# A change to a kernel

A Trainium2 kernel in raw Bass for eight cores. Each change is traced through the code before it is run; then its result is given, and at the end why.

## The inputs

The reference program's inputs, by name, type and shape, before any split over the cores:

~~~text
dense_ctx: float32 [1024, 16]
ids: int32 [1024, 32]
tbl_0: float32 [125000, 64]
tbl_1: float32 [1000, 64]
tbl_2: float32 [125000, 64]
tbl_3: float32 [12500, 64]
tbl_4: float32 [125000, 64]
tbl_5: float32 [12500, 64]
tbl_6: float32 [1250, 64]
tbl_7: float32 [1000, 64]
tbl_8: float32 [12500, 64]
tbl_9: float32 [1000, 64]
tbl_10: float32 [12500, 64]
tbl_11: float32 [1000, 64]
tbl_12: float32 [12500, 64]
tbl_13: float32 [1250, 64]
tbl_14: float32 [1250, 64]
tbl_15: float32 [12500, 64]
tbl_16: float32 [12500, 64]
tbl_17: float32 [1000, 64]
tbl_18: float32 [12500, 64]
tbl_19: float32 [1250, 64]
tbl_20: float32 [1250, 64]
tbl_21: float32 [1000, 64]
tbl_22: float32 [1250, 64]
tbl_23: float32 [1250, 64]
tbl_24: float32 [1250, 64]
tbl_25: float32 [1250, 64]
tbl_26: float32 [1000, 64]
tbl_27: float32 [1000, 64]
tbl_28: float32 [1000, 64]
tbl_29: float32 [1000, 64]
tbl_30: float32 [1000, 64]
tbl_31: float32 [1000, 64]
W_top1: float32 [512, 512]
b_top1: float32 [512]
W_top2: float32 [512, 256]
b_top2: float32 [256]
W_top3: float32 [256, 1]
L0_rec_W: float32 [496, 64, 64]
~~~

## The kernel

This version passes the check below.

~~~python
from contextlib import ExitStack
import concourse.bass as bass
from concourse import mybir
FP32 = mybir.dt.float32
INT32 = mybir.dt.int32
ALU = mybir.AluOpType
ACT = mybir.ActivationFunctionType
AXIS = mybir.AxisListType
CORES = 8
BATCH, FIELDS, DIM, DENSE = 1024, 32, 64, 16
HID1, HID2 = 512, 256
PART = 128
ROWS = BATCH // CORES
PAIRS = FIELDS * (FIELDS - 1) // 2
FEATURES = PAIRS + DENSE
KT = FEATURES // PART
O1 = HID1 // PART
BANK = 512
BANK_PAIRS = BANK // DIM
STEP_PAIRS = 2 * BANK_PAIRS
assert ROWS == PART and FEATURES == KT * PART
RING = 3
PROD_RING = 6
ACT_SHARE = 5
ACT_SHARE_ALONE = 7
W_CHUNK = 8
FOLD_FROM = 22
WARM_UP = 20
SUM_LAG = 2
W_AHEAD = 2
TURN_BANKS = 2
GATHER_BOUND = 6
TURN_AHEAD = 2
Z_LAG = 6
def pair_row(i, j):
    return i * (2 * FIELDS - i - 1) // 2 + j - i - 1
def plan():
    halves, steps = ([], []), []
    for i in reversed(range(FIELDS - 1)):
        ends = list(range(i + 1, FIELDS, STEP_PAIRS)) + [FIELDS]
        if i == 0:
            ends.insert(-1, ends[-2] + BANK_PAIRS)
        for j, end in zip(ends, ends[1:]):
            chunks = []
            for c in range(j, end, BANK_PAIRS):
                half = 1 if i == 0 and j == ends[-3] else i % 2
                count = min(BANK_PAIRS, end - c)
                chunks.append((half, len(halves[half]), count))
                halves[half].extend(pair_row(i, c + k) for k in range(count))
            steps.append((i, j, end - j, chunks))
    assert len(halves[0]) == len(halves[1]) == PAIRS // 2
    return halves, steps
HALVES, STEPS = plan()
HALF_PAIRS = PAIRS // 2
NSTEPS = len(STEPS)
def first_step(i):
    return next(s for s, step in enumerate(STEPS) if step[0] == i)
def last_step_of_tile(k):
    return max(s for s, (i, j, n, _) in enumerate(STEPS)
               if pair_row(i, j) < PART * (k + 1) and pair_row(i, j) + n > PART * k)
def act_pairs(s):
    return STEPS[s][2] * (ACT_SHARE if folds(s) else ACT_SHARE_ALONE) // STEP_PAIRS
def folds(s):
    return FOLD_FROM <= s < NSTEPS - 2
def w_loads():
    loads = []
    for at in range(0, HALF_PAIRS, W_CHUNK):
        end = min(at + W_CHUNK, HALF_PAIRS)
        need = min(s for s, step in enumerate(STEPS) for _, first, count in step[3]
                   if first < end and first + count > at)
        loads.append((need, "w", at, end))
    return sorted(loads) + [(NSTEPS, "w1", k, k + 1) for k in reversed(range(KT))]
W_LOADS = w_loads()
def load_of(what, place):
    return next(n for n, (_, kind, first, end) in enumerate(W_LOADS) if kind == what and first <= place < end)
def transposes():
    uses = []
    for m in reversed(range(FIELDS // 2)):
        if m == FIELDS // 2 - 1:
            at = 0
        elif m >= FIELDS // 2 - GATHER_BOUND:
            at = first_step(2 * m + 1)
        else:
            at = first_step(2 * m + 1) - TURN_AHEAD
        uses.append((at, "x", m))
    uses += [(last_step_of_tile(k) + Z_LAG, "z", k) for k in range(1, KT)]
    uses.append((NSTEPS, "z", 0))
    return sorted(uses, key=lambda u: u[0])
TRANSPOSES = transposes()
FIELD_USE = {m: u for u, (_, what, m) in enumerate(TRANSPOSES) if what == "x"}
TILE_USE = {k: u for u, (_, what, k) in enumerate(TRANSPOSES) if what == "z"}
def build(nc, ids, dense, tables, W, W_top1, b_top1, W_top2, b_top2, W_top3, y):
    with ExitStack() as ctx:
        def sb(name, shape, dt=FP32):
            return ctx.enter_context(nc.sbuf_tensor(name, shape, dt))
        def ps(name, shape):
            return ctx.enter_context(nc.psum_tensor(name, shape, FP32))
        def sem(name):
            return ctx.enter_context(nc.semaphore(name))
        ids_sb = sb("ids_sb", [PART, FIELDS], INT32)
        rows = sb("rows", [PART, FIELDS, DIM])
        x_stat = sb("x_stat", [PART, FIELDS + 1, ROWS])
        w = sb("w", [PART, HALF_PAIRS * DIM])
        prod = sb("prod", [PART, PROD_RING, STEP_PAIRS, DIM])
        z = sb("z", [PART, FEATURES])
        zT = sb("zT", [PART, KT, ROWS])
        h1T = sb("h1T", [PART, O1, ROWS])
        w1 = sb("w1", [PART, KT, HID1])
        w2 = sb("w2", [PART, O1, HID2])
        w3_all = sb("w3_all", [PART, HID2])
        b1 = sb("b1", [PART, O1])
        b2_row = sb("b2_row", [1, HID2])
        ones = sb("ones", [1, ROWS])
        ident = sb("ident", [PART, PART])
        y_terms = sb("y_terms", [PART, HID2])
        y_sb = sb("y_sb", [PART, 1])
        left = ps("left", [PART, RING, STEP_PAIRS, DIM])
        turned = ps("turned", [PART, TURN_BANKS, BANK // ROWS, ROWS])
        h1_slot, h2_slot = NSTEPS % RING, (NSTEPS + 1) % RING
        h1_acc = left[:, h1_slot, :, :].rearrange("p (h n) e -> p h (n e)", h=2)
        h2_acc = left[:, h2_slot, 0:HID2 // DIM, :].rearrange("p n e -> p (n e)")
        ids_in = sem("ids_in")
        fields_in = [sem(f"fields_in{m}") for m in range(FIELDS // 2)]
        loads_in = [sem(f"loads_in{n}") for n in range(len(W_LOADS))]
        dense_in, b1_in, b2_in, w3_in = sem("dense_in"), sem("b1_in"), sem("b2_in"), sem("w3_in")
        w2_in, folded = sem("w2_in"), sem("folded")
        ident_zeroed, ident_made = sem("ident_zeroed"), sem("ident_made")
        x_zeroed, ones_made = sem("x_zeroed"), sem("ones_made")
        turned_ready, turned_copied = sem("turned_ready"), sem("turned_copied")
        left_ready, prod_ready = sem("left_ready"), sem("prod_ready")
        act_summed, dve_summed = sem("act_summed"), sem("dve_summed")
        h1_ready, h1_relu, h2_ready = sem("h1_ready"), sem("h1_relu"), sem("h2_ready")
        y_ready, y_out = sem("y_ready"), sem("y_out")
        ACT_STEPS = [s for s in range(NSTEPS) if act_pairs(s)]
        def act_sums(s):
            return sum(t <= s for t in ACT_STEPS)
        block = ctx.enter_context(nc.Block())
        @block.sync
        def _(sp):
            sp.dma_start(ids_sb[:, :], ids).then_inc(ids_in, 16)
            for n, (_, what, first, end) in enumerate(W_LOADS):
                if n >= W_AHEAD:
                    sp.wait_ge(loads_in[n - W_AHEAD], 16)
                if what == "w":
                    cols = slice(DIM * first, DIM * end)
                    sp.dma_start(w[:, cols], W[:, cols]).then_inc(loads_in[n], 16)
                else:
                    sp.dma_start(w1[:, first, :], W_top1[PART * first:PART * end, :]).then_inc(loads_in[n], 16)
            sp.dma_start(w2[:, :, :], W_top2.rearrange("(k p) n -> p k n", p=PART)).then_inc(w2_in, 16)
            sp.wait_ge(y_ready, 1)
            sp.dma_start(y, y_sb[:, :]).then_inc(y_out, 16)
            sp.wait_ge(y_out, 16)
        @block.gpsimd
        def _(pool):
            nc.gpsimd.memset(ident[:, :], 0.0).then_inc(ident_zeroed, 1)
            pool.wait_ge(ident_zeroed, 1)
            nc.gpsimd.affine_select(out=ident[:, :], in_=ident[:, :], compare_op=ALU.not_equal, fill=1.0,
                                    base=0, pattern=[[-1, PART]], channel_multiplier=1).then_inc(ident_made, 1)
            pool.wait_ge(ids_in, 16)
            for f in reversed(range(FIELDS)):
                nc.gpsimd.indirect_dma_start(
                    rows[:, f, :], None, tables[f][:, :],
                    bass.IndirectOffsetOnAxis(ap=ids_sb[:, f:f + 1], axis=0),
                ).then_inc(fields_in[f // 2], 16)
            for m in range(FIELDS // 2):
                pool.wait_ge(fields_in[m], 32)
            for s in range(NSTEPS):
                if folds(s):
                    pool.wait_ge(prod_ready, s + 1)
                    terms = prod[:, s % PROD_RING, act_pairs(s):STEPS[s][2], :]
                    nc.gpsimd.tensor_tensor(terms[:, :, 0:DIM // 2], terms[:, :, 0:DIM // 2],
                                            terms[:, :, DIM // 2:DIM], ALU.add).then_inc(folded, 1)
        @block.tensor
        def _(pe):
            def free_bank(u):
                if u >= TURN_BANKS:
                    pe.wait_ge(turned_copied, u - TURN_BANKS + 1)
            def turn_fields(m, u):
                pe.wait_ge(fields_in[m], 32)
                free_bank(u)
                nc.tensor.transpose(turned[:, u % TURN_BANKS, 0, :],
                                    rows[:, 2 * m:2 * m + 2, :].rearrange("p f d -> p (f d)"),
                                    ident[:, :]).then_inc(turned_ready, 1)
            def turn_tile(k, u):
                s = last_step_of_tile(k)
                pe.wait_ge(act_summed, act_sums(s))
                pe.wait_ge(dve_summed, s + 1)
                if k == KT - 1:
                    pe.wait_ge(dense_in, 16)
                free_bank(u)
                nc.tensor.transpose(turned[:, u % TURN_BANKS, 0, :], z[:, PART * k:PART * k + PART], ident[:, :]).then_inc(turned_ready, 1)
            def add_tile(k):
                pe.wait_ge(turned_copied, TILE_USE[k] + 1)
                pe.wait_ge(loads_in[load_of("w1", k)], 16)
                for o in range(O1):
                    at = ROWS * (o % 2)
                    last = nc.tensor.matmul(h1_acc[:, o // 2, at:at + ROWS], w1[:, k, PART * o:PART * o + PART],
                                            zT[:, k, :], start=(k == KT - 1 and o % 2 == 0), stop=(k == 0), skip_group_check=True)
                    if k == 0 and o % 2:
                        last.then_inc(h1_ready, 1)
            pe.wait_ge(ident_made, 1)
            loads_seen = set()
            for _ in range(WARM_UP):
                nc.tensor.matmul(left[:, 0, 0:2, :].rearrange("p n e -> p (n e)"), ident[:, :], ident[:, :],
                                 start=True, stop=True)
            pe.wait_ge(x_zeroed, 1)
            for s, (i, j, pairs, chunks) in enumerate(STEPS):
                if s >= RING:
                    pe.wait_ge(prod_ready, s - RING + 1)
                for u, (at, what, which) in enumerate(TRANSPOSES):
                    if at == s:
                        (turn_fields if what == "x" else turn_tile)(which, u)
                if s == first_step(i):
                    pe.wait_ge(turned_copied, FIELD_USE[i // 2] + 1)
                for c, (half, first, count) in enumerate(chunks):
                    for n in sorted({load_of("w", first), load_of("w", first + count - 1)} - loads_seen):
                        pe.wait_ge(loads_in[n], 16)
                        loads_seen.add(n)
                    last = nc.tensor.matmul(
                        left[:, s % RING, BANK_PAIRS * c:BANK_PAIRS * c + count, :].rearrange("p n e -> p (n e)"),
                        x_stat[:, i if half == i % 2 else FIELDS, :], w[:, DIM * first:DIM * (first + count)],
                        start=True, stop=True)
                last.then_inc(left_ready, 1)
            pe.wait_ge(prod_ready, NSTEPS - RING + 1)
            for k in reversed(range(1, KT)):
                add_tile(k)
            turn_tile(0, TILE_USE[0])
            pe.wait_ge(ones_made, 1)
            pe.wait_ge(b2_in, 16)
            pe.wait_ge(prod_ready, NSTEPS - RING + 2)
            nc.tensor.matmul(h2_acc, ones[:, :], b2_row[:, :], start=True, stop=False)
            add_tile(0)
            pe.wait_ge(w2_in, 16)
            for k in range(O1):
                pe.wait_ge(h1_relu, k + 1)
                last = nc.tensor.matmul(h2_acc, h1T[:, k, :], w2[:, k, :], start=False, stop=(k == O1 - 1))
            last.then_inc(h2_ready, 1)
        @block.vector
        def _(dve):
            nc.vector.memset(ones[:, :], 1.0).then_inc(ones_made, 1)
            nc.vector.memset(x_stat[:, :, :], 0.0).then_inc(x_zeroed, 1)
            def sum_rest(s):
                i, j, pairs, _ = STEPS[s]
                a = act_pairs(s)
                dve.wait_ge(prod_ready, s + 1)
                col = pair_row(i, j)
                if folds(s):
                    dve.wait_ge(folded, s - FOLD_FROM + 1)
                nc.vector.tensor_reduce(z[:, col + a:col + pairs],
                                        prod[:, s % PROD_RING, a:pairs, 0:DIM // 2 if folds(s) else DIM],
                                        AXIS.X, ALU.add).then_inc(dve_summed, 1)
            for s, (i, j, pairs, chunks) in enumerate(STEPS):
                dve.wait_ge(left_ready, s + 1)
                if s >= PROD_RING:
                    dve.wait_ge(dve_summed, s - PROD_RING + 1)
                    if act_sums(s - PROD_RING):
                        dve.wait_ge(act_summed, act_sums(s - PROD_RING))
                nc.vector.tensor_tensor(prod[:, s % PROD_RING, 0:pairs, :], left[:, s % RING, 0:pairs, :],
                                        rows[:, j:j + pairs, :], ALU.mult).then_inc(prod_ready, 1)
                if s >= SUM_LAG:
                    sum_rest(s - SUM_LAG)
            for s in range(NSTEPS - SUM_LAG, NSTEPS):
                sum_rest(s)
            dve.wait_ge(w3_in, 16)
            dve.wait_ge(h2_ready, 1)
            nc.vector.scalar_tensor_tensor(y_terms[:, :], h2_acc, 0.0, w3_all[:, :], ALU.max, ALU.mult,
                                           accum_out=y_sb[:, :]).then_inc(y_ready, 1)
        @block.scalar
        def _(act):
            act.dma_start(b1[:, :], b_top1).then_inc(b1_in, 16)
            act.dma_start(z[:, PAIRS:FEATURES], dense).then_inc(dense_in, 16)
            act.dma_start(b2_row[:, :], b_top2.rearrange("(a n) -> a n", a=1)).then_inc(b2_in, 16)
            act.dma_start(w3_all[:, :], W_top3.rearrange("n a -> a n").broadcast_to([PART, HID2])).then_inc(w3_in, 16)
            def copy_turned(u):
                at, what, which = TRANSPOSES[u]
                act.wait_ge(turned_ready, u + 1)
                if what == "z":
                    nc.scalar.copy(zT[:, which, :], turned[:, u % TURN_BANKS, 0, :]).then_inc(turned_copied, 1)
                    return
                even, odd = slice(0, DIM), slice(DIM, PART)
                copies = [(even, 2 * which, even)]
                if which < FIELDS // 2 - 1:
                    copies.append((odd, 2 * which + 1, odd))
                if which == 0:
                    copies.append((odd, FIELDS, even))
                for to, place, source in copies:
                    last = nc.scalar.copy(x_stat[to, place, :], turned[source, u % TURN_BANKS, 0, :])
                last.then_inc(turned_copied, 1)
            def sum_first(s):
                i, j, pairs, _ = STEPS[s]
                act.wait_ge(prod_ready, s + 1)
                col = pair_row(i, j)
                for k in range(act_pairs(s)):
                    terms = prod[:, s % PROD_RING, k, :]
                    last = nc.scalar.activation(terms, terms, ACT.Copy, accum_out=z[:, col + k:col + k + 1])
                last.then_inc(act_summed, 1)
            done = 0
            for s in range(NSTEPS):
                while done < len(TRANSPOSES) and TRANSPOSES[done][0] <= s + 2 and TRANSPOSES[done][0] < NSTEPS:
                    copy_turned(done)
                    done += 1
                if act_pairs(s):
                    sum_first(s)
            copy_turned(TILE_USE[0])
            act.wait_ge(b1_in, 16)
            for o in range(O1):
                if o % 2 == 0:
                    act.wait_ge(h1_ready, o // 2 + 1)
                at = ROWS * (o % 2)
                nc.scalar.activation(h1T[:, o, :], h1_acc[:, o // 2, at:at + ROWS], ACT.Relu,
                                     bias=b1[:, o:o + 1]).then_inc(h1_relu, 1)
def kernel(**inputs):
    import numpy as np
    import concourse.bacc as bacc
    from concourse.bass_utils import run_bass_kernel_spmd
    nc = bacc.Bacc("TRN2", target_bir_lowering=False, num_devices=CORES)
    W = np.asarray(inputs["L0_rec_W"])
    weights = {"W": np.ascontiguousarray(np.concatenate(
        [W[half].transpose(1, 0, 2).reshape(DIM, HALF_PAIRS * DIM) for half in HALVES]))}
    weights["b_top1"] = np.ascontiguousarray(np.asarray(inputs["b_top1"]).reshape(O1, PART).T)
    for name in [f"tbl_{f}" for f in range(FIELDS)] + ["W_top1", "W_top2", "b_top2", "W_top3"]:
        weights[name] = np.ascontiguousarray(inputs[name])
    batch = {name: np.asarray(inputs[name]) for name in ("ids", "dense_ctx")}
    in_maps = [{**{f"in_{n}": a for n, a in weights.items()},
                **{f"in_{n}": np.ascontiguousarray(a[ROWS * c:ROWS * (c + 1)]) for n, a in batch.items()}}
               for c in range(CORES)]
    ap = {name: nc.dram_tensor(name, a.shape, mybir.dt.from_np(a.dtype), kind="ExternalInput").ap()
          for name, a in in_maps[0].items()}
    y = nc.dram_tensor("out_y", (ROWS, 1), FP32, kind="ExternalOutput").ap()
    build(nc, ap["in_ids"], ap["in_dense_ctx"], [ap[f"in_tbl_{f}"] for f in range(FIELDS)], ap["in_W"],
          ap["in_W_top1"], ap["in_b_top1"], ap["in_W_top2"], ap["in_b_top2"], ap["in_W_top3"], y)
    r = run_bass_kernel_spmd(nc, in_maps, core_ids=list(range(CORES)))
    return np.concatenate([r.results[c]["out_y"] for c in range(CORES)])
~~~

## The check

Each version is built for the chip and then run in the instruction-level simulator with its race detector on. The run must end, and the outputs must be finite and agree with the reference within bounds. A version can fail by a data race, a semaphore race, a deadlock, NaN or inf, wrong values, a read of memory that it has not written, or a refusal by the build. The simulator fills memory that was never written with NaN and refuses most reads of bytes that still belong to an earlier tile.

## Change 1, to the kernel above

~~~diff
--- before.py
+++ after.py
@@ -15,75 +15,90 @@
 FEATURES = PAIRS + DENSE
 KT = FEATURES // PART
 O1 = HID1 // PART
+O2 = HID2 // PART
 BANK = 512
 BANK_PAIRS = BANK // DIM
-STEP_PAIRS = 2 * BANK_PAIRS
+BLOCKS = FIELDS // 2
 assert ROWS == PART and FEATURES == KT * PART
 RING = 3
-PROD_RING = 6
-ACT_SHARE = 5
-ACT_SHARE_ALONE = 7
-W_CHUNK = 8
-FOLD_FROM = 22
+PROD_RING = 8
 WARM_UP = 20
-SUM_LAG = 2
-W_AHEAD = 2
+MOVED_BLOCK = 8
+FOLD_BLOCK = 4
+ACT_SHARE = {False: 3, True: 3}
+SUM_LAG = {False: 1, True: 3}
+W_FIRST, W_CHUNK = (6, 14, 22, 22), 23
 TURN_BANKS = 2
 GATHER_BOUND = 6
 TURN_AHEAD = 2
 Z_LAG = 6
 def pair_row(i, j):
     return i * (2 * FIELDS - i - 1) // 2 + j - i - 1
+class Step:
+    def __init__(self, block, j, count, pieces, banks, fields):
+        self.block, self.j, self.count, self.pieces, self.banks, self.fields = block, j, count, pieces, banks, fields
+        self.near = fields is not None
+        self.fold = not self.near and block <= FOLD_BLOCK and not (block == 0 and j + 2 * BANK_PAIRS > FIELDS)
+        self.act = count if self.near else min(count, ACT_SHARE[self.fold] if count > 2 else count // 2)
+        self.places = []
+    def column(self, bank, k):
+        if self.near:
+            i = self.fields[k] - 1
+            return pair_row(i, i + 1)
+        return pair_row(2 * self.block + bank, self.j) + k
+    def columns(self):
+        return [self.column(b, k) for b in range(self.banks) for k in range(self.count)]
+def near_step(block, blocks):
+    fields = [2 * m + 1 for m in sorted(blocks)]
+    return Step(block, None, len(fields), [(0, 0, f - 1, f, 1) for f in fields], 1, fields)
 def plan():
-    halves, steps = ([], []), []
-    for i in reversed(range(FIELDS - 1)):
-        ends = list(range(i + 1, FIELDS, STEP_PAIRS)) + [FIELDS]
-        if i == 0:
-            ends.insert(-1, ends[-2] + BANK_PAIRS)
-        for j, end in zip(ends, ends[1:]):
-            chunks = []
-            for c in range(j, end, BANK_PAIRS):
-                half = 1 if i == 0 and j == ends[-3] else i % 2
-                count = min(BANK_PAIRS, end - c)
-                chunks.append((half, len(halves[half]), count))
-                halves[half].extend(pair_row(i, c + k) for k in range(count))
-            steps.append((i, j, end - j, chunks))
+    steps = []
+    for m in reversed(range(BLOCKS)):
+        if m == 0:
+            steps.append(near_step(0, (0, 1)))
+        for n, j in enumerate(range(2 * m + 2, FIELDS, BANK_PAIRS)):
+            count = min(BANK_PAIRS, FIELDS - j)
+            half = 1 if m == MOVED_BLOCK and n == 0 else 0
+            steps.append(Step(m, j, count, [(0, half, 2 * m, j, count), (1, 1, 2 * m + 1, j, count)], 2, None))
+        if m == MOVED_BLOCK:
+            steps.append(near_step(m, range(MOVED_BLOCK, BLOCKS)))
+        if m == 2:
+            steps.append(near_step(m, range(2, MOVED_BLOCK)))
+    halves = ([], [])
+    for step in steps:
+        for bank, half, i, j, count in step.pieces:
+            step.places.append(len(halves[half]))
+            halves[half].extend(pair_row(i, j + k) for k in range(count))
     assert len(halves[0]) == len(halves[1]) == PAIRS // 2
+    assert sorted(halves[0] + halves[1]) == list(range(PAIRS))
     return halves, steps
 HALVES, STEPS = plan()
 HALF_PAIRS = PAIRS // 2
 NSTEPS = len(STEPS)
-def first_step(i):
-    return next(s for s, step in enumerate(STEPS) if step[0] == i)
+FOLDS = [s for s, step in enumerate(STEPS) if step.fold]
+DVE_SUMS = [s for s, step in enumerate(STEPS) if step.act < step.count]
+def first_step(m):
+    return next(s for s, step in enumerate(STEPS) if step.block == m)
 def last_step_of_tile(k):
-    return max(s for s, (i, j, n, _) in enumerate(STEPS)
-               if pair_row(i, j) < PART * (k + 1) and pair_row(i, j) + n > PART * k)
-def act_pairs(s):
-    return STEPS[s][2] * (ACT_SHARE if folds(s) else ACT_SHARE_ALONE) // STEP_PAIRS
-def folds(s):
-    return FOLD_FROM <= s < NSTEPS - 2
+    return max(s for s, step in enumerate(STEPS) if any(PART * k <= c < PART * (k + 1) for c in step.columns()))
 def w_loads():
-    loads = []
-    for at in range(0, HALF_PAIRS, W_CHUNK):
-        end = min(at + W_CHUNK, HALF_PAIRS)
-        need = min(s for s, step in enumerate(STEPS) for _, first, count in step[3]
-                   if first < end and first + count > at)
-        loads.append((need, "w", at, end))
-    return sorted(loads) + [(NSTEPS, "w1", k, k + 1) for k in reversed(range(KT))]
+    ends, at = [], 0
+    for n in W_FIRST:
+        at += n
+        ends.append(at)
+    while at < HALF_PAIRS:
+        at = min(at + W_CHUNK, HALF_PAIRS)
+        ends.append(at)
+    return list(zip([0] + ends, ends))
 W_LOADS = w_loads()
-def load_of(what, place):
-    return next(n for n, (_, kind, first, end) in enumerate(W_LOADS) if kind == what and first <= place < end)
+def load_of(place):
+    return next(n for n, (first, end) in enumerate(W_LOADS) if first <= place < end)
 def transposes():
-    uses = []
-    for m in reversed(range(FIELDS // 2)):
-        if m == FIELDS // 2 - 1:
-            at = 0
-        elif m >= FIELDS // 2 - GATHER_BOUND:
-            at = first_step(2 * m + 1)
-        else:
-            at = first_step(2 * m + 1) - TURN_AHEAD
-        uses.append((at, "x", m))
-    uses += [(last_step_of_tile(k) + Z_LAG, "z", k) for k in range(1, KT)]
+    uses = [(0, "x", BLOCKS - 1)]
+    for m in reversed(range(BLOCKS - 1)):
+        at = first_step(m)
+        uses.append((at if m >= BLOCKS - GATHER_BOUND else at - TURN_AHEAD, "x", m))
+    uses += [(min(last_step_of_tile(k) + Z_LAG, NSTEPS), "z", k) for k in range(1, KT)]
     uses.append((NSTEPS, "z", 0))
     return sorted(uses, key=lambda u: u[0])
 TRANSPOSES = transposes()
@@ -99,56 +114,53 @@
             return ctx.enter_context(nc.semaphore(name))
         ids_sb = sb("ids_sb", [PART, FIELDS], INT32)
         rows = sb("rows", [PART, FIELDS, DIM])
-        x_stat = sb("x_stat", [PART, FIELDS + 1, ROWS])
+        x_stat = sb("x_stat", [PART, BLOCKS, ROWS])
+        x_moved = sb("x_moved", [PART, ROWS])
         w = sb("w", [PART, HALF_PAIRS * DIM])
-        prod = sb("prod", [PART, PROD_RING, STEP_PAIRS, DIM])
+        prod = sb("prod", [PART, PROD_RING, 2, BANK_PAIRS, DIM])
         z = sb("z", [PART, FEATURES])
         zT = sb("zT", [PART, KT, ROWS])
         h1T = sb("h1T", [PART, O1, ROWS])
+        h2T = sb("h2T", [PART, O2, ROWS])
         w1 = sb("w1", [PART, KT, HID1])
         w2 = sb("w2", [PART, O1, HID2])
-        w3_all = sb("w3_all", [PART, HID2])
+        w3 = sb("w3", [PART, O2])
         b1 = sb("b1", [PART, O1])
-        b2_row = sb("b2_row", [1, HID2])
-        ones = sb("ones", [1, ROWS])
+        b2 = sb("b2", [PART, O2])
         ident = sb("ident", [PART, PART])
-        y_terms = sb("y_terms", [PART, HID2])
-        y_sb = sb("y_sb", [PART, 1])
-        left = ps("left", [PART, RING, STEP_PAIRS, DIM])
+        y_sb = sb("y_sb", [1, ROWS])
+        left = ps("left", [PART, RING, 2, BANK_PAIRS, DIM])
         turned = ps("turned", [PART, TURN_BANKS, BANK // ROWS, ROWS])
         h1_slot, h2_slot = NSTEPS % RING, (NSTEPS + 1) % RING
-        h1_acc = left[:, h1_slot, :, :].rearrange("p (h n) e -> p h (n e)", h=2)
-        h2_acc = left[:, h2_slot, 0:HID2 // DIM, :].rearrange("p n e -> p (n e)")
+        h1_acc = left[:, h1_slot, :, :, :].rearrange("p h n e -> p h (n e)")
+        h2_acc = left[:, h2_slot, :, :, :].rearrange("p h n e -> p h (n e)")
+        y_bank = TILE_USE[0] % TURN_BANKS
+        y_acc = turned[0:1, 1 - y_bank, 0, :]
         ids_in = sem("ids_in")
-        fields_in = [sem(f"fields_in{m}") for m in range(FIELDS // 2)]
-        loads_in = [sem(f"loads_in{n}") for n in range(len(W_LOADS))]
-        dense_in, b1_in, b2_in, w3_in = sem("dense_in"), sem("b1_in"), sem("b2_in"), sem("w3_in")
-        w2_in, folded = sem("w2_in"), sem("folded")
+        fields_in = [sem(f"fields_in{m}") for m in range(BLOCKS)]
+        w_in = [sem(f"w_in{n}") for n in range(len(W_LOADS))]
+        w1_in, w2_in, w3_in = sem("w1_in"), sem("w2_in"), sem("w3_in")
+        dense_in, b1_in, b2_in = sem("dense_in"), sem("b1_in"), sem("b2_in")
         ident_zeroed, ident_made = sem("ident_zeroed"), sem("ident_made")
-        x_zeroed, ones_made = sem("x_zeroed"), sem("ones_made")
         turned_ready, turned_copied = sem("turned_ready"), sem("turned_copied")
-        left_ready, prod_ready = sem("left_ready"), sem("prod_ready")
+        left_ready, prod_ready, folded = sem("left_ready"), sem("prod_ready"), sem("folded")
         act_summed, dve_summed = sem("act_summed"), sem("dve_summed")
         h1_ready, h1_relu, h2_ready = sem("h1_ready"), sem("h1_relu"), sem("h2_ready")
-        y_ready, y_out = sem("y_ready"), sem("y_out")
-        ACT_STEPS = [s for s in range(NSTEPS) if act_pairs(s)]
-        def act_sums(s):
-            return sum(t <= s for t in ACT_STEPS)
+        h2_relu = [sem(f"h2_relu{t}") for t in range(O2)]
+        y_added, y_ready, y_out = sem("y_added"), sem("y_ready"), sem("y_out")
+        def dve_sums(s):
+            return sum(t <= s for t in DVE_SUMS)
         block = ctx.enter_context(nc.Block())
         @block.sync
         def _(sp):
             sp.dma_start(ids_sb[:, :], ids).then_inc(ids_in, 16)
-            for n, (_, what, first, end) in enumerate(W_LOADS):
-                if n >= W_AHEAD:
-                    sp.wait_ge(loads_in[n - W_AHEAD], 16)
-                if what == "w":
-                    cols = slice(DIM * first, DIM * end)
-                    sp.dma_start(w[:, cols], W[:, cols]).then_inc(loads_in[n], 16)
-                else:
-                    sp.dma_start(w1[:, first, :], W_top1[PART * first:PART * end, :]).then_inc(loads_in[n], 16)
+            for n, (first, end) in enumerate(W_LOADS):
+                cols = slice(DIM * first, DIM * end)
+                sp.dma_start(w[:, cols], W[:, cols]).then_inc(w_in[n], 16)
+            sp.dma_start(w1[:, :, :], W_top1.rearrange("(k p) n -> p k n", p=PART)).then_inc(w1_in, 16)
             sp.dma_start(w2[:, :, :], W_top2.rearrange("(k p) n -> p k n", p=PART)).then_inc(w2_in, 16)
             sp.wait_ge(y_ready, 1)
-            sp.dma_start(y, y_sb[:, :]).then_inc(y_out, 16)
+            sp.dma_start(y.rearrange("b a -> a b"), y_sb[:, :]).then_inc(y_out, 16)
             sp.wait_ge(y_out, 16)
         @block.gpsimd
         def _(pool):
@@ -162,14 +174,13 @@
                     rows[:, f, :], None, tables[f][:, :],
                     bass.IndirectOffsetOnAxis(ap=ids_sb[:, f:f + 1], axis=0),
                 ).then_inc(fields_in[f // 2], 16)
-            for m in range(FIELDS // 2):
+            for m in range(BLOCKS):
                 pool.wait_ge(fields_in[m], 32)
-            for s in range(NSTEPS):
-                if folds(s):
-                    pool.wait_ge(prod_ready, s + 1)
-                    terms = prod[:, s % PROD_RING, act_pairs(s):STEPS[s][2], :]
-                    nc.gpsimd.tensor_tensor(terms[:, :, 0:DIM // 2], terms[:, :, 0:DIM // 2],
-                                            terms[:, :, DIM // 2:DIM], ALU.add).then_inc(folded, 1)
+            for s in FOLDS:
+                pool.wait_ge(prod_ready, s + 1)
+                terms = prod[:, s % PROD_RING, :, STEPS[s].act:STEPS[s].count, :]
+                nc.gpsimd.tensor_tensor(terms[:, :, :, 0:DIM // 2], terms[:, :, :, 0:DIM // 2],
+                                        terms[:, :, :, DIM // 2:DIM], ALU.add).then_inc(folded, 1)
         @block.tensor
         def _(pe):
             def free_bank(u):
@@ -183,15 +194,15 @@
                                     ident[:, :]).then_inc(turned_ready, 1)
             def turn_tile(k, u):
                 s = last_step_of_tile(k)
-                pe.wait_ge(act_summed, act_sums(s))
-                pe.wait_ge(dve_summed, s + 1)
+                pe.wait_ge(act_summed, s + 1)
+                pe.wait_ge(dve_summed, dve_sums(s))
                 if k == KT - 1:
                     pe.wait_ge(dense_in, 16)
                 free_bank(u)
-                nc.tensor.transpose(turned[:, u % TURN_BANKS, 0, :], z[:, PART * k:PART * k + PART], ident[:, :]).then_inc(turned_ready, 1)
+                nc.tensor.transpose(turned[:, u % TURN_BANKS, 0, :], z[:, PART * k:PART * k + PART],
+                                    ident[:, :]).then_inc(turned_ready, 1)
             def add_tile(k):
                 pe.wait_ge(turned_copied, TILE_USE[k] + 1)
-                pe.wait_ge(loads_in[load_of("w1", k)], 16)
                 for o in range(O1):
                     at = ROWS * (o % 2)
                     last = nc.tensor.matmul(h1_acc[:, o // 2, at:at + ROWS], w1[:, k, PART * o:PART * o + PART],
@@ -199,109 +210,128 @@
                     if k == 0 and o % 2:
                         last.then_inc(h1_ready, 1)
             pe.wait_ge(ident_made, 1)
+            for _ in range(WARM_UP):
+                nc.tensor.matmul(left[:, 0, 0, 0:2, :].rearrange("p n e -> p (n e)"), ident[:, :], ident[:, :],
+                                 start=True, stop=True)
             loads_seen = set()
-            for _ in range(WARM_UP):
-                nc.tensor.matmul(left[:, 0, 0:2, :].rearrange("p n e -> p (n e)"), ident[:, :], ident[:, :],
-                                 start=True, stop=True)
-            pe.wait_ge(x_zeroed, 1)
-            for s, (i, j, pairs, chunks) in enumerate(STEPS):
+            for s, step in enumerate(STEPS):
                 if s >= RING:
                     pe.wait_ge(prod_ready, s - RING + 1)
                 for u, (at, what, which) in enumerate(TRANSPOSES):
                     if at == s:
                         (turn_fields if what == "x" else turn_tile)(which, u)
-                if s == first_step(i):
-                    pe.wait_ge(turned_copied, FIELD_USE[i // 2] + 1)
-                for c, (half, first, count) in enumerate(chunks):
-                    for n in sorted({load_of("w", first), load_of("w", first + count - 1)} - loads_seen):
-                        pe.wait_ge(loads_in[n], 16)
-                        loads_seen.add(n)
-                    last = nc.tensor.matmul(
-                        left[:, s % RING, BANK_PAIRS * c:BANK_PAIRS * c + count, :].rearrange("p n e -> p (n e)"),
-                        x_stat[:, i if half == i % 2 else FIELDS, :], w[:, DIM * first:DIM * (first + count)],
-                        start=True, stop=True)
+                if s == first_step(step.block):
+                    pe.wait_ge(turned_copied, FIELD_USE[step.block] + 1)
+                for n, ((bank, half, i, j, count), place) in enumerate(zip(step.pieces, step.places)):
+                    for load in sorted({load_of(place), load_of(place + count - 1)} - loads_seen):
+                        pe.wait_ge(w_in[load], 16)
+                        loads_seen.add(load)
+                    at = slice(DIM * half, DIM * half + DIM)
+                    k = n if step.near else 0
+                    x = x_stat[at, i // 2, :] if half == i % 2 else x_moved[at, :]
+                    last = nc.tensor.matmul(left[:, s % RING, bank, k:k + count, :].rearrange("p n e -> p (n e)"),
+                                            x, w[at, DIM * place:DIM * (place + count)], start=True, stop=True)
                 last.then_inc(left_ready, 1)
             pe.wait_ge(prod_ready, NSTEPS - RING + 1)
+            pe.wait_ge(w1_in, 16)
+            for u, (at, what, which) in enumerate(TRANSPOSES):
+                if at == NSTEPS and which:
+                    turn_tile(which, u)
             for k in reversed(range(1, KT)):
                 add_tile(k)
             turn_tile(0, TILE_USE[0])
-            pe.wait_ge(ones_made, 1)
-            pe.wait_ge(b2_in, 16)
+            add_tile(0)
             pe.wait_ge(prod_ready, NSTEPS - RING + 2)
-            nc.tensor.matmul(h2_acc, ones[:, :], b2_row[:, :], start=True, stop=False)
-            add_tile(0)
             pe.wait_ge(w2_in, 16)
             for k in range(O1):
                 pe.wait_ge(h1_relu, k + 1)
-                last = nc.tensor.matmul(h2_acc, h1T[:, k, :], w2[:, k, :], start=False, stop=(k == O1 - 1))
-            last.then_inc(h2_ready, 1)
+                for t in range(O2):
+                    last = nc.tensor.matmul(h2_acc[:, t, 0:ROWS], w2[:, k, PART * t:PART * t + PART], h1T[:, k, :],
+                                            start=(k == 0), stop=(k == O1 - 1))
+                    if k == O1 - 1:
+                        last.then_inc(h2_ready, 1)
+            pe.wait_ge(w3_in, 16)
+            pe.wait_ge(turned_copied, TILE_USE[0])
+            for t in range(O2):
+                pe.wait_ge(h2_relu[t], 1)
+                last = nc.tensor.matmul(y_acc, w3[:, t:t + 1], h2T[:, t, :], start=(t == 0), stop=(t == O2 - 1))
+            last.then_inc(y_added, 1)
         @block.vector
         def _(dve):
-            nc.vector.memset(ones[:, :], 1.0).then_inc(ones_made, 1)
-            nc.vector.memset(x_stat[:, :, :], 0.0).then_inc(x_zeroed, 1)
-            def sum_rest(s):
-                i, j, pairs, _ = STEPS[s]
-                a = act_pairs(s)
-                dve.wait_ge(prod_ready, s + 1)
-                col = pair_row(i, j)
-                if folds(s):
-                    dve.wait_ge(folded, s - FOLD_FROM + 1)
-                nc.vector.tensor_reduce(z[:, col + a:col + pairs],
-                                        prod[:, s % PROD_RING, a:pairs, 0:DIM // 2 if folds(s) else DIM],
-                                        AXIS.X, ALU.add).then_inc(dve_summed, 1)
-            for s, (i, j, pairs, chunks) in enumerate(STEPS):
+            def multiply(s):
+                step = STEPS[s]
                 dve.wait_ge(left_ready, s + 1)
                 if s >= PROD_RING:
-                    dve.wait_ge(dve_summed, s - PROD_RING + 1)
-                    if act_sums(s - PROD_RING):
-                        dve.wait_ge(act_summed, act_sums(s - PROD_RING))
-                nc.vector.tensor_tensor(prod[:, s % PROD_RING, 0:pairs, :], left[:, s % RING, 0:pairs, :],
-                                        rows[:, j:j + pairs, :], ALU.mult).then_inc(prod_ready, 1)
-                if s >= SUM_LAG:
-                    sum_rest(s - SUM_LAG)
-            for s in range(NSTEPS - SUM_LAG, NSTEPS):
+                    dve.wait_ge(act_summed, s - PROD_RING + 1)
+                    if dve_sums(s - PROD_RING):
+                        dve.wait_ge(dve_summed, dve_sums(s - PROD_RING))
+                out = prod[:, s % PROD_RING, 0:step.banks, 0:step.count, :]
+                factor = left[:, s % RING, 0:step.banks, 0:step.count, :]
+                if step.near:
+                    fields = rows[:, step.fields[0]:step.fields[-1] + 1:2, :]
+                    nc.vector.tensor_tensor(out[:, 0, :, :], factor[:, 0, :, :], fields, ALU.mult).then_inc(prod_ready, 1)
+                    return
+                fields = rows[:, step.j:step.j + step.count, :].rearrange("p n e -> p (n e)")
+                nc.vector.tensor_tensor(out.rearrange("p h n e -> p h (n e)"), factor.rearrange("p h n e -> p h (n e)"),
+                                        fields.unsqueeze(1).broadcast_to([PART, 2, step.count * DIM]),
+                                        ALU.mult).then_inc(prod_ready, 1)
+            def sum_rest(s):
+                step = STEPS[s]
+                dve.wait_ge(prod_ready, s + 1)
+                if step.fold:
+                    dve.wait_ge(folded, FOLDS.index(s) + 1)
+                n = step.count - step.act
+                first, second = step.column(0, step.act), step.column(1, step.act)
+                out = z[:, first:first + 2 * (second - first)].rearrange("p (h n) -> p h n", h=2)[:, :, 0:n]
+                terms = prod[:, s % PROD_RING, :, step.act:step.count, 0:DIM // 2 if step.fold else DIM]
+                nc.vector.tensor_reduce(out, terms, AXIS.X, ALU.add).then_inc(dve_summed, 1)
+            summed = 0
+            for s in range(NSTEPS):
+                multiply(s)
+                while summed < len(DVE_SUMS) and DVE_SUMS[summed] <= s - SUM_LAG[STEPS[DVE_SUMS[summed]].fold]:
+                    sum_rest(DVE_SUMS[summed])
+                    summed += 1
+            for s in DVE_SUMS[summed:]:
                 sum_rest(s)
-            dve.wait_ge(w3_in, 16)
-            dve.wait_ge(h2_ready, 1)
-            nc.vector.scalar_tensor_tensor(y_terms[:, :], h2_acc, 0.0, w3_all[:, :], ALU.max, ALU.mult,
-                                           accum_out=y_sb[:, :]).then_inc(y_ready, 1)
+            dve.wait_ge(h2_ready, 2)
+            dve.wait_ge(b2_in, 16)
+            nc.vector.tensor_scalar(h2T[:, 1, :], h2_acc[:, 1, 0:ROWS], b2[:, 1:2], 0.0, ALU.add, ALU.max).then_inc(h2_relu[1], 1)
+            dve.wait_ge(y_added, 1)
+            nc.vector.tensor_copy(y_sb[:, :], y_acc).then_inc(y_ready, 1)
         @block.scalar
         def _(act):
             act.dma_start(b1[:, :], b_top1).then_inc(b1_in, 16)
             act.dma_start(z[:, PAIRS:FEATURES], dense).then_inc(dense_in, 16)
-            act.dma_start(b2_row[:, :], b_top2.rearrange("(a n) -> a n", a=1)).then_inc(b2_in, 16)
-            act.dma_start(w3_all[:, :], W_top3.rearrange("n a -> a n").broadcast_to([PART, HID2])).then_inc(w3_in, 16)
+            with nc.allow_non_contiguous_dma(reason="a bias and a column, 1 KB each"):
+                act.dma_start(b2[:, :], b_top2.rearrange("(t p) -> p t", p=PART)).then_inc(b2_in, 16)
+                act.dma_start(w3[:, :], W_top3.rearrange("(t p) a -> p (t a)", p=PART)).then_inc(w3_in, 16)
             def copy_turned(u):
                 at, what, which = TRANSPOSES[u]
                 act.wait_ge(turned_ready, u + 1)
+                source = turned[:, u % TURN_BANKS, 0, :]
                 if what == "z":
-                    nc.scalar.copy(zT[:, which, :], turned[:, u % TURN_BANKS, 0, :]).then_inc(turned_copied, 1)
+                    nc.scalar.copy(zT[:, which, :], source).then_inc(turned_copied, 1)
                     return
-                even, odd = slice(0, DIM), slice(DIM, PART)
-                copies = [(even, 2 * which, even)]
-                if which < FIELDS // 2 - 1:
-                    copies.append((odd, 2 * which + 1, odd))
-                if which == 0:
-                    copies.append((odd, FIELDS, even))
-                for to, place, source in copies:
-                    last = nc.scalar.copy(x_stat[to, place, :], turned[source, u % TURN_BANKS, 0, :])
-                last.then_inc(turned_copied, 1)
+                if which == MOVED_BLOCK:
+                    nc.scalar.copy(x_moved[DIM:PART, :], source[0:DIM, :])
+                nc.scalar.copy(x_stat[:, which, :], source).then_inc(turned_copied, 1)
             def sum_first(s):
-                i, j, pairs, _ = STEPS[s]
+                step = STEPS[s]
                 act.wait_ge(prod_ready, s + 1)
-                col = pair_row(i, j)
-                for k in range(act_pairs(s)):
-                    terms = prod[:, s % PROD_RING, k, :]
-                    last = nc.scalar.activation(terms, terms, ACT.Copy, accum_out=z[:, col + k:col + k + 1])
+                for bank in range(step.banks):
+                    for k in range(step.act):
+                        terms = prod[:, s % PROD_RING, bank, k, :]
+                        col = step.column(bank, k)
+                        last = nc.scalar.activation(terms, terms, ACT.Copy, accum_out=z[:, col:col + 1])
                 last.then_inc(act_summed, 1)
             done = 0
             for s in range(NSTEPS):
                 while done < len(TRANSPOSES) and TRANSPOSES[done][0] <= s + 2 and TRANSPOSES[done][0] < NSTEPS:
                     copy_turned(done)
                     done += 1
-                if act_pairs(s):
-                    sum_first(s)
-            copy_turned(TILE_USE[0])
+                sum_first(s)
+            for u in range(done, len(TRANSPOSES)):
+                copy_turned(u)
             act.wait_ge(b1_in, 16)
             for o in range(O1):
                 if o % 2 == 0:
@@ -309,6 +339,9 @@
                 at = ROWS * (o % 2)
                 nc.scalar.activation(h1T[:, o, :], h1_acc[:, o // 2, at:at + ROWS], ACT.Relu,
                                      bias=b1[:, o:o + 1]).then_inc(h1_relu, 1)
+            act.wait_ge(b2_in, 16)
+            act.wait_ge(h2_ready, 1)
+            nc.scalar.activation(h2T[:, 0, :], h2_acc[:, 0, 0:ROWS], ACT.Relu, bias=b2[:, 0:1]).then_inc(h2_relu[0], 1)
 def kernel(**inputs):
     import numpy as np
     import concourse.bacc as bacc
~~~

### Trace

1. Hunks in order.
- Constants: `PROD_RING` 8, `MOVED_BLOCK`, `FOLD_BLOCK`, `SUM_LAG` by fold, `W_FIRST`/`W_CHUNK`.
- `Step`, `near_step`, `plan`: blocks of two fields, two banks a step, near pairs in own steps.
- `w_loads`, `transposes`: new chunks and times.
- Buffers: `x_stat` [128,16,128], new `x_moved`, `h2T`, `w3`, `b2`; `prod`, `left` gain a bank axis; `y_acc` lies in `turned`.
- Queues: SP drops pacing; Pool folds two banks; PE uses 64-row operands and a transposed top; DVE multiplies with a broadcast; ACT copies once and loses the zeroing.

2. Plan by hand. Far steps per block, m=14 down to 0: 1,1,1,1,2,2,2,2,3,3,3,3,4,4,4, plus near steps after blocks 8 and 2 and before block 0. Indices: m=14..11 are 0..3, m=10 4-5, m=9 6-7, m=8 8-9, near 10, m=7 11-12, m=6 13-15, m=5 16-18, m=4 19-21, m=3 22-24, m=2 25-28, near 29, m=1 30-33, near 34, m=0 35-38. `NSTEPS`=39. Halves: each bank has 240 far pairs; half 0 gets 240+16-8=248, half 1 240+8=248. The asserts hold. Chunks: 6+14+22+22=64, and 184/23=8 more, ending at 248. A run of at most 8 places cannot span three chunks, so waiting for the chunks of its two ends suffices.

3. Operands. `x_stat[at, i // 2, :]` takes partitions 0:64 for even i and 64:128 for odd. The transposed pair has the same layout, and one copy fills all 128 partitions, so no zeroing is needed. The exception is step 8, piece `(0, 1, 16, 18, 8)`: it reads `x_moved[64:128]`, written from `source[0:64]` just before the copy that carries `turned_copied`. ScalarE is strict FIFO, and PE waits for `FIELD_USE[8] + 1` at step 8. Both matmul operands start on the same partition.

4. Do two row tiles share a PSUM bank? The Trainium skill's PSUM page warns that different row tiles may not access one bank at once. Far pieces go to banks 0 and 1 of a slot; near pieces all use rows 0:64 in bank 0; the next step takes another slot. When a slot returns, `prod_ready, s - RING + 1` stands between. `left_ready` hangs on the last matmul only, and the TensorE page states that matmuls complete in program order.

5. Transposes. Uses: u0 x15, u1 x14 (at 0), u2..u4 (1,2,3), u5 x10 and u6 x9 (4), u7 x8 (6), u8 x7 (9), u9 x6 (11), u10 x5 (14), then z3, x4, x3, x2, x1, x0. Tile 3 ends at step 10, so z3 is at 16 (u11); tiles 1 and 2 end at near step 29, so z1, z2 are at 35 (u17, u18); z0 is u19. x0 is at 32, ahead of step 34, where `first_step(0)` makes PE wait.

6. Deadlock? ACT at s=33 runs u17 and u18 before `sum_first(33)`. PE at step 35 needs `prod_ready` 33, `act_summed` 30 (33 are issued) and DVE sums through step 28. Step 28 folds, lag 3, so its sum follows multiply 31. Multiply 32 needs `act_summed` 25. u18 needs `turned_copied` 17, met by u16, copied at ACT s=30. No cycle. At the start, ACT s=0 takes u0..u3; PE steps 0..2 have no `prod_ready` wait. At s=14, u11 needs PE step 16: `act_summed` 11, with 14 available. Closed.

7. `prod` reuse. Multiply s writes slot s%8 after `act_summed >= s-7` and the DVE sums through s-8. Every step has act at least 1 (count 2 gives 1), so `act_summed` counts steps. The Pool's writes precede the DVE sum through `folded`. Folds are 19-28, 30-33, 35, 36; steps 37 and 38 do not fold as j+16>32. `FOLDS.index(s) + 1` agrees with the Pool's order. DVE's own waits name sums already issued: lag is at most 3, ring is 8.

8. Output columns. `second - first` is 30-2m, at least n everywhere; at m=14, first=492, second=494, n=1, slice end 496, below 512. ACT and DVE columns are disjoint. During z3's transpose only columns below 376 are written; after step 29 only block 0 and 1 columns, up to 117, remain.

9. Shapes. Pool terms have three free dimensions (2, n, 32), as the three-pattern tensor-tensor layout allows; the reduce input has three too. The multiply is flattened to (2, count·64) against a zero-step broadcast of `rows`. Near fields 17..31, 5..15 and 1,3 step by 2. `rows` reads follow PE's `fields_in` waits through `left_ready`.

10. Accumulators. `h1_slot`=0, last used by step 36; PE waits `prod_ready` 37. `h2_slot`=1, step 37; PE waits 38. `h2_acc[:, t, 0:ROWS]` puts t in separate banks, each with its own `start`, so interleaving clears nothing. ACT reads bank 0 at `h2_ready` 1 while PE writes bank 1; DVE takes bank 1 at 2.

11. `y_acc`: `y_bank`=19%2=1, so it uses bank 0, whose last tenant is u18; `turned_copied >= 19` covers u0..u18. Does ACT still read bank 1? Different bank, and u19 is finished before h1 anyway. The output is [1,128]; `y.rearrange("b a -> a b")` matches it.

12. Top layer values. `w2[:, k, 128t:]` as stationary with `h1T[:, k, :]` moving gives h2 transposed; `b2[p, t]` is `b_top2[128t+p]`, and `w3` likewise. Could `"(t p) a -> p (t a)"` be refused, t stepping 128 beside a unit dimension a? Dimension a has size 1, so one stride describes the pair; how the builder treats this is not printed. The strided loads sit under `allow_non_contiguous_dma`. `b2_in`, `w3_in`, `w1_in`, `w2_in` are all waited before use.

13. Space. PSUM: 6+2 banks, exactly 8. SBUF: `x_stat` drops by about 8.5 KB, `prod` grows by 8 KB; `ones`, `w3_all`, `y_terms` go; small growth overall.

14. Weighing. No fault is established. The riskiest new access is `y_acc` in a transpose bank, closed by `pe.wait_ge(turned_copied, TILE_USE[0])`; next is the moved half, closed by the `FIELD_USE` wait. The remaining doubt is builder treatment of the new access patterns. The forecast is a pass.

Verdict before the run: it passes the check (chance of passing: 83 in 100).

### Result

The version passed the check. It also gave the right result on a Trainium2 chip.

## Why change 1 passed

A near version failed with a semaphore race:

~~~text
SemaphoreRace: DVE (I-733) increments semaphore 147:h2_relu from 1 to 2 and is not ordered after PE (I-498)'s wait for it >= 1, which can be met by Activation (I-1047) (incremented it to 1) and also by this update: on hardware the wait may pass after either.
~~~

From that version to this one:

~~~diff
--- before.py
+++ after.py
@@ -146,5 +146,6 @@
         left_ready, prod_ready, folded = sem("left_ready"), sem("prod_ready"), sem("folded")
         act_summed, dve_summed = sem("act_summed"), sem("dve_summed")
-        h1_ready, h1_relu, h2_ready, h2_relu = sem("h1_ready"), sem("h1_relu"), sem("h2_ready"), sem("h2_relu")
+        h1_ready, h1_relu, h2_ready = sem("h1_ready"), sem("h1_relu"), sem("h2_ready")
+        h2_relu = [sem(f"h2_relu{t}") for t in range(O2)]
         y_added, y_ready, y_out = sem("y_added"), sem("y_ready"), sem("y_out")
         def dve_sums(s):
@@ -253,5 +254,5 @@
             pe.wait_ge(turned_copied, TILE_USE[0])
             for t in range(O2):
-                pe.wait_ge(h2_relu, t + 1)
+                pe.wait_ge(h2_relu[t], 1)
                 last = nc.tensor.matmul(y_acc, w3[:, t:t + 1], h2T[:, t, :], start=(t == 0), stop=(t == O2 - 1))
             last.then_inc(y_added, 1)
@@ -295,5 +296,5 @@
             dve.wait_ge(h2_ready, 2)
             dve.wait_ge(b2_in, 16)
-            nc.vector.tensor_scalar(h2T[:, 1, :], h2_acc[:, 1, 0:ROWS], b2[:, 1:2], 0.0, ALU.add, ALU.max).then_inc(h2_relu, 1)
+            nc.vector.tensor_scalar(h2T[:, 1, :], h2_acc[:, 1, 0:ROWS], b2[:, 1:2], 0.0, ALU.add, ALU.max).then_inc(h2_relu[1], 1)
             dve.wait_ge(y_added, 1)
             nc.vector.tensor_copy(y_sb[:, :], y_acc).then_inc(y_ready, 1)
@@ -341,5 +342,5 @@
             act.wait_ge(b2_in, 16)
             act.wait_ge(h2_ready, 1)
-            nc.scalar.activation(h2T[:, 0, :], h2_acc[:, 0, 0:ROWS], ACT.Relu, bias=b2[:, 0:1]).then_inc(h2_relu, 1)
+            nc.scalar.activation(h2T[:, 0, :], h2_acc[:, 0, 0:ROWS], ACT.Relu, bias=b2[:, 0:1]).then_inc(h2_relu[0], 1)
 def kernel(**inputs):
     import numpy as np
~~~

The change ends with two engines filling `h2T`: ScalarE writes `h2T[:, 0, :]` after `h2_ready` 1, VectorE writes `h2T[:, 1, :]` after `h2_ready` 2. Nothing orders these two writes. PE reads both halves for `y_acc`, and that is where the near version broke.

It holds because each half has its own semaphore: `h2_relu = [sem(f"h2_relu{t}") for t in range(O2)]`. `pe.wait_ge(h2_relu[t], 1)` can therefore be met only by the engine that wrote half t.

The near version used one `h2_relu` with `pe.wait_ge(h2_relu, t + 1)`. Its message names PE (I-498) waiting for at least 1, Activation (I-1047) raising the count to 1, and DVE (I-733) raising it from 1 to 2. On hardware DVE could arrive first, and PE could then read half 0 before ScalarE had written it. That order was not run. The rule behind the message is that an increment which a wait did not count, but by which the wait can also be met, must be ordered after that wait or after the increments that the wait counted.

`h2_ready`, by contrast, has PE as its only producer, and the TensorE page states that matmuls complete in program order. The version also gave the right result on a chip. The kernel before the change had no `h2_relu`.

The trace in hindsight. No step traced `h2_relu`, the place the near version broke; step 10 stopped at `h2_ready`. The plan, transpose, ring and column counts of steps 2 and 5 to 8 recount correctly and support the pass.

Step 1, "ACT copies once and loses the zeroing": the removed `x_stat` memset was `nc.vector`'s, and block 8 is copied twice, into `x_moved` and `x_stat`.

Step 13, "small growth overall": per partition SBUF shrinks by 2036 bytes. `x_stat` loses 8704 and `ones`, `w3_all`, `y_terms`, `b2_row` lose 3584; `prod` gains 8192, `h2T` 1024, `x_moved` 512, `y_sb` 508, `w3` and `b2` 16.

Step 12 left the builder's view of `"(t p) a -> p (t a)"` open; the result settles it as accepted.

To carry over. When a change splits the producers of one buffer over two engines, check for each consumer wait which engines can raise its semaphore. If an increment that the wait does not count can also meet it, and is ordered neither after the wait nor after the increments that it counts, the count does not say which half is written.
